# A change to a kernel

A Trainium2 kernel in Tile for eight cores. Each change is traced through the code before it is run; then its result is given, and at the end why.

## The inputs

From the reference program:

~~~python
kernel_name = 'mk_seq_preln_d1_jaxref_r8_76c04f'
_drawn_inputs = setup_float32
def setup_float32(seed: int=0):
    np.random.seed(seed)
    _w = jnp.asarray
    def _L0_attn_setup():
        import jax, jax.numpy as jnp
        import numpy as np
        D_MODEL = 128
        H = 16
        DH = D_MODEL // H
        WIN = 7
        PAD = WIN // 2
        B, L = (2, 512)
        key = jax.random.key(0)
        ks = jax.random.split(key, 12)
        s = lambda k, shape: jax.random.normal(k, shape, dtype=jnp.float32) * 0.02
        return {'x': jax.random.normal(ks[0], (B, L, D_MODEL), dtype=jnp.float32), 'wq': s(ks[1], (D_MODEL, D_MODEL)), 'wk': s(ks[2], (D_MODEL, D_MODEL)), 'wv': s(ks[3], (D_MODEL, D_MODEL)), 'wo': s(ks[4], (D_MODEL, D_MODEL)), 'bo': s(ks[5], (D_MODEL,)), 'cw1': s(ks[6], (H, 32, 1)), 'cb1': s(ks[7], (H, 32)), 'cw2': s(ks[8], (H, 32, 32)), 'cb2': s(ks[9], (H, 32)), 'cw3': s(ks[10], (H, 1, 32)), 'cb3': s(ks[11], (H, 1))}
    _L0_attn_in = _L0_attn_setup()
    def _L0_ffn_setup():
        import jax, jax.numpy as jnp
        import numpy as np
        HIDDEN = 128
        FFN = 512
        NUM_EXPERTS = 8
        TOP_K = 2
        BATCH, SEQ = (2, 256)
        key = jax.random.key(0)
        ks = jax.random.split(key, 6)
        s_h = 1.0 / np.sqrt(HIDDEN)
        s_f = 1.0 / np.sqrt(FFN)
        return {'hidden_states': jax.random.normal(ks[0], (BATCH, SEQ, HIDDEN), jnp.float32), 'gate_w': jax.random.uniform(ks[1], (HIDDEN, NUM_EXPERTS), jnp.float32, -s_h, s_h), 'gate_b': jax.random.uniform(ks[2], (NUM_EXPERTS,), jnp.float32, -s_h, s_h), 'w1': jax.random.uniform(ks[3], (NUM_EXPERTS, HIDDEN, FFN), jnp.float32, -s_h, s_h), 'w3': jax.random.uniform(ks[4], (NUM_EXPERTS, HIDDEN, FFN), jnp.float32, -s_h, s_h), 'w2': jax.random.uniform(ks[5], (NUM_EXPERTS, FFN, HIDDEN), jnp.float32, -s_f, s_f)}
    _L0_ffn_in = _L0_ffn_setup()
    _d = {'L0_attn_x': _L0_attn_in['x'], 'L0_attn_wq': _L0_attn_in['wq'], 'L0_attn_wk': _L0_attn_in['wk'], 'L0_attn_wv': _L0_attn_in['wv'], 'L0_attn_wo': _L0_attn_in['wo'], 'L0_attn_bo': _L0_attn_in['bo'], 'L0_attn_cw1': _L0_attn_in['cw1'], 'L0_attn_cb1': _L0_attn_in['cb1'], 'L0_attn_cw2': _L0_attn_in['cw2'], 'L0_attn_cb2': _L0_attn_in['cb2'], 'L0_attn_cw3': _L0_attn_in['cw3'], 'L0_attn_cb3': _L0_attn_in['cb3'], 'L0_ffn_gate_w': _L0_ffn_in['gate_w'], 'L0_ffn_gate_b': _L0_ffn_in['gate_b'], 'L0_ffn_w1': _L0_ffn_in['w1'], 'L0_ffn_w3': _L0_ffn_in['w3'], 'L0_ffn_w2': _L0_ffn_in['w2']}
    _x0 = _d['L0_attn_x']
    _d['L0_attn_x'] = jax.random.normal(jax.random.fold_in(jax.random.key(0), 1), (4, 1024, 128), dtype=_x0.dtype)
    del _x0
    return _d
def setup_float32(seed=0):
    import zlib
    import numpy as np
    out = dict(_drawn_inputs(seed))
    spreads = {}
    factors = {'L0_attn_wq': 8.0,
     'L0_attn_wk': 8.0,
     'L0_attn_wv': 2.694,
     'L0_attn_cw1': 64.0,
     'L0_attn_cb1': 64.0,
     'L0_attn_cw2': 64.0,
     'L0_attn_cb2': 64.0,
     'L0_attn_cw3': 64.0,
     'L0_ffn_gate_b': 3.245,
     'L0_attn_cb3': 8.0}
    for name, (base, spread) in spreads.items():
        noise = np.random.default_rng([zlib.crc32(name.encode()), seed]).standard_normal(out[name].shape)
        drawn = base * np.exp(spread * noise) if base else spread * noise
        out[name] = jnp.asarray(drawn.astype(out[name].dtype))
    for name, factor in factors.items():
        out[name] = (out[name] * factor).astype(out[name].dtype)
    return out
def setup_inputs():
    return {k: jnp.asarray(v).astype(jnp.bfloat16) for k, v in setup_float32(0).items()}
~~~

## The kernel

This version passes the check below. Lines that stand in the diff are not repeated here, as marked.

~~~python
from concourse import mybir
import concourse.bass as bass
from concourse.ap import AP
from concourse.libnrt import CoreAddress, get_dma_mask_from_physical, logical_to_physical_core_id
F32 = mybir.dt.float32
BF = mybir.dt.bfloat16
U32 = mybir.dt.uint32
ALU = mybir.AluOpType
ACTF = mybir.ActivationFunctionType
AX = mybir.AxisListType
ET = mybir.EngineType
P = 128
D = 128
H = 16
W = 7
T = 512
NE = 8
FF = 512
EPS = 1e-5
def input_shard_spec():
    return {"L0_attn_x": (("core_a", "core_b"), None, None)}
def win(tile_ap, start, n):
    base = tile_ap[:, start:start + n]
    return AP(base.tensor, base.offset, [list(base.ap[0]), [1, W], [1, n]])
def bc(ap, axis, n):
    a = ap.unsqueeze(axis)
    s = list(a.shape)
    s[axis] = n
    return a.to_broadcast(s)
def kernel(tc, ins, outs):
    nc = tc.nc
    out = outs[0]
    I = {k.replace("L0_attn_", "").replace("L0_ffn_", "f_"): v[(slice(None),) * len(v.shape)] for k, v in ins.items()}
    x = I["x"]
    V, S, G, PE, SP = nc.vector, nc.scalar, nc.gpsimd, nc.tensor, nc.sync
    from contextlib import ExitStack
    with ExitStack() as es:
        cst = es.enter_context(tc.sbuf_pool(name="cst", bufs=1))
# ... lines 39 to 55 stand in the diff
        V.memset(hmask[:], 1.0)
        G.affine_select(out=hmask[:, 0:1], in_=hmask[:, 0:1], pattern=[[0, 1]], compare_op=ALU.is_ge, fill=0.0, base=-3, channel_multiplier=1)
        G.affine_select(out=hmask[:, 1:2], in_=hmask[:, 1:2], pattern=[[0, 1]], compare_op=ALU.is_ge, fill=0.0, base=2, channel_multiplier=-1)
        xs = sb([P, 2, 2, D], BF, "xs")
        xr = x[0, bass.ds(half * T, T), :].rearrange("(c p j) d -> c p (j d)", p=P, c=2)
        xh = sb([6, D], BF, "xh")
        wn = sb([P, 4, D], BF, "wn")
        cw2s = sb([P, 4, 32], BF, "cw2s")
        cw1s = sb([P, 4], BF, "cw1s")
        cb1s = sb([P, 4], BF, "cb1s")
        cb2s = sb([P, 4], BF, "cb2s")
        cw3s = sb([P, 4], BF, "cw3s")
        cb3s = sb([1, H], BF, "cb3s")
        bob = sb([1, D], BF, "bob")
        gws = sb([P, NE], BF, "gws")
        gbs = sb([1, NE], BF, "gbs")
        w1s = sb([P, NE, FF], BF, "w1s")
        w3s = sb([P, NE, FF], BF, "w3s")
        w2s = sb([P, NE, 4, D], BF, "w2s")
        with nc.allow_non_contiguous_dma(reason="tiny"):
            S.dma_start(out=cw1s[:], in_=I["cw1"].rearrange("(t h) j o -> (h j) (t o)", h=4))
            S.dma_start(out=cb1s[:], in_=I["cb1"].rearrange("(t h) j -> (h j) t", h=4))
            S.dma_start(out=cw2s[:], in_=I["cw2"].rearrange("(t h) j i -> (h j) t i", h=4))
        for i, k in enumerate(("wq", "wk", "wv")):
            S.dma_start(out=wn[:, i], in_=I[k][:, :])
        for c in range(2):
            SP.dma_start(out=xs[:, c].rearrange("p j d -> p (j d)"), in_=xr[c])
        SP.dma_start(out=xh[:], in_=x[0, 509:515, :])
        with nc.allow_non_contiguous_dma(reason="tiny"):
            SP.dma_start(out=cb2s[:], in_=I["cb2"].rearrange("(t h) j -> (h j) t", h=4))
            SP.dma_start(out=cw3s[:], in_=I["cw3"].rearrange("(t h) o i -> (h i) (t o)", h=4))
        SP.dma_start(out=cb3s[:], in_=I["cb3"].rearrange("h o -> o h"))
        SP.dma_start(out=wn[:, 3], in_=I["wo"][:, :])
        for e0, e1 in ((0, 2), (2, 4), (4, 6), (6, 8)):
            SP.dma_start(out=w1s[:, e0:e1], in_=I["f_w1"][e0:e1].rearrange("e d f -> d e f"))
# ... lines 91 to 232 stand in the diff
        mx, z, den = pair([P, 2, H], F32, "mx"), pair([P, 2, W, H], F32, "z"), pair([P, 2, H], F32, "den")
        fwT, prod2 = pair([W * H, 256], BF, "fwT"), pair([P, W, 256], BF, "prod2")
        x2, xn2, xn2T, mv2 = pair([P, 2, D], F32, "x2"), pair([P, 2, D], BF, "xn2"), pair([P, 256], BF, "xn2T"), pair([P, 2, 2], F32, "mv2")
        m8, i8, oh, sel = pair([P, 2, 8], F32, "m8"), pair([P, 2, 8], U32, "i8"), pair([P, 2, 2, NE], F32, "oh"), pair([P, 2, NE], BF, "sel")
# ... lines 237 to 243 stand in the diff
                PE.matmul(w_[:, 0:N], lhsT=ones[:], rhs=bc(ones[:], 1, N), start=True, stop=True)
        def s_prod(c, h):
            t = c * 256 + h[0]
            n = h[1] - h[0]
            V.tensor_tensor(prod[c][:, :, h[0]:h[1]], bc(qT[:, t:t + n], 1, W), win(kT, t, n), ALU.mult)
        def s_sc(c, b):
            B["sc", c] = bank(b, [P, 2, W, H])
            for j in range(2):
                for w in range(W):
                    PE.matmul(B["sc", c][:, j, w], lhsT=prod[c][:, w, j * P:(j + 1) * P], rhs=hB[:], start=True, stop=True)
        def s_mx(c):
            V.tensor_reduce(mx[c][:], B["sc", c][:].rearrange("p j w h -> p j h w"), AX.X, ALU.max)
        def s_z(c):
            V.tensor_tensor(z[c][:], B["sc", c][:], bc(mx[c][:], 2, W), ALU.subtract)
        def s_ee(c):
            S.activation(ee[c][:], z[c][:], ACTF.Exp, scale=float(8.0 ** -0.5))
        def s_u2(c):
            V.tensor_tensor(u2[c][:], bc(ee[c][:].rearrange("p j w h -> p j (w h)"), 1, 2), bc(conn2[:].rearrange("p k w h -> p k (w h)"), 2, 2), ALU.mult)
        def s_den(c):
            V.tensor_reduce(den[c][:], u2[c][:, 1].rearrange("p j (w h) -> p j h w", w=W), AX.X, ALU.add)
        def s_rec(c):
            V.reciprocal(den[c][:], den[c][:])
        def s_fw(c):
            V.tensor_tensor(fw[c][:], u2[c][:, 0].rearrange("p j (w h) -> p j w h", w=W), bc(den[c][:], 2, W), ALU.mult)
        def s_pft(c, b):
            B["pft", c] = bank(b, [W * H, 2, P], BF)
            for j in range(2):
                PE.transpose(B["pft", c][:, j], fw[c][:, j].rearrange("p w h -> p (w h)"), idb[:])
        def s_fwT(c):
            S.copy(fwT[c][:], B["pft", c][:].rearrange("q j p -> q (j p)"))
        def s_pa(c, b):
            B["pa", c] = bank(b, [P, 2, D])
            for j in range(2):
                PE.matmul(B["pa", c][:, j], lhsT=idb[:], rhs=xs[:, c, j], start=(j == 0), stop=False, skip_group_check=True)
                PE.matmul(B["pa", c][:, j], lhsT=ones[0:1, :], rhs=bob[:], start=False, stop=False, skip_group_check=True)
        def s_pf(c, g, b):
            B["pf", c, g] = bank(b, [P, 2, 256])
            for w in range(2 * g, min(2 * g + 2, W)):
                PE.matmul(B["pf", c, g][:, w - 2 * g], lhsT=esel[:, w], rhs=fwT[c][:], start=True, stop=True)
        def s_fx(c, g):
            n = min(2, W - 2 * g)
            fx = hp.tile([P, 2, 256], BF, name="fx")
            S.copy(fx[:, 0:n], B["pf", c, g][:, 0:n])
            B["pf", c, g] = fx
        def s_p2(c, g):
            n = min(2, W - 2 * g)
            V.tensor_tensor(prod2[c][:, 2 * g:2 * g + n], B["pf", c, g][:, 0:n], win(vT, c * 256, 256)[:, 2 * g:2 * g + n], ALU.mult)
        def s_proj(c, g):
            for w in range(2 * g, min(2 * g + 2, W)):
                for j in range(2):
                    PE.matmul(B["pa", c][:, j], lhsT=prod2[c][:, w].rearrange("d (p j) -> d j p", j=2)[:, j], rhs=wT[:, 3], start=False, stop=(w == W - 1), skip_group_check=True)
        def s_stats(c):
            sts = [wk.tile([P, 6], F32, name="lnst", bufs=4) for _ in range(2)]
            for j in range(2):
                V.bn_stats(sts[j][:], B["pa", c][:, j])
            for j in range(2):
                V.bn_aggr(mv2[c][:, j], sts[j][:])
        def s_rstd(c):
            B["rs", c] = rstd(mv2[c], 2)
        def s_apply(c):
            for j in range(2):
                lnapply(xn2[c][:, j], B["pa", c][:, j], mv2[c][:, j, 0:1], B["rs", c][:, j:j + 1])
        def s_x2(c):
            S.copy(x2[c][:], B["pa", c][:])
        def s_pt(c, b):
            B["pt", c] = bank(b, [P, 2, P], BF)
            for j in range(2):
                PE.transpose(B["pt", c][:, j], xn2[c][:, j], idb[:])
        def s_xn2T(c):
            S.copy(xn2T[c][:], B["pt", c][:].rearrange("d j p -> d (j p)"))
        def s_pg(c, b):
            B["pg", c] = bank(b, [P, 2, NE])
            for j in range(2):
                PE.matmul(B["pg", c][:, j], lhsT=ones[0:1, :], rhs=gbs[:], start=True, stop=False)
                PE.matmul(B["pg", c][:, j], lhsT=xn2T[c][:, j * P:(j + 1) * P], rhs=gws[:], start=False, stop=True)
        def s_top(c):
            for j in range(2):
                V.max(m8[c][:, j], B["pg", c][:, j])
            for j in range(2):
                V.max_index(i8[c][:, j], m8[c][:, j], B["pg", c][:, j])
        def s_sel(c):
            V.tensor_tensor(oh[c][:], bc(bc(io8[:], 1, 2), 1, 2), bc(i8[c][:, :, 0:2].rearrange("p j k -> p k j"), 3, NE), ALU.is_equal)
            V.tensor_tensor(sel[c][:], oh[c][:, 0], oh[c][:, 1], ALU.add)
        def s_pp(c, b):
            pp = B["pp", c] = bank(b, [P, 2, NE])
            PE.matmul(pp[:, 0], lhsT=utri[:], rhs=sel[c][:, 0], start=True, stop=True)
            PE.matmul(pp[:, 1], lhsT=ones[:], rhs=sel[c][:, 0], start=True, stop=False)
            PE.matmul(pp[:, 1], lhsT=utri[:], rhs=sel[c][:, 1], start=False, stop=True)
        def s_posm(c):
            V.tensor_tensor(posm[c][:], B["pp", c][:], sel[c][:], ALU.mult)
        def s_G(c, j):
            V.tensor_tensor(Gt[c][:, j], io1[:], bc(posm[c][:, j], 1, P), ALU.is_equal)
        def s_gw(c):
            G.tensor_tensor(dl[c][:], m8[c][:, :, 0], m8[c][:, :, 1], ALU.subtract)
            S.activation(th[c][:], dl[c][:], ACTF.Tanh, scale=0.5)
            G.tensor_scalar(ww[c][:, 0], th[c][:], 0.5, 0.5, ALU.mult, ALU.add)
            G.tensor_scalar(ww[c][:, 1], th[c][:], -0.5, 0.5, ALU.mult, ALU.add)
            G.tensor_tensor(oh[c][:], oh[c][:], bc(ww[c][:], 3, NE), ALU.mult)
            G.tensor_tensor(cw[c][:], oh[c][:, 0], oh[c][:, 1], ALU.add)
        def s_C(c, j):
            G.tensor_tensor(Ct[c][:, j], Gt[c][:, j], bc(cw[c][:, j], 1, P), ALU.mult)
        def s_px(c, j, bs):
            for q in range(2):
                if j == 0:
                    B["px", c, q] = bank(bs[q], [P, P, 4])
                PE.matmul(B["px", c, q][:], lhsT=xn2[c][:, j], rhs=Gt[c][:, j, :, 4 * q:4 * q + 4], start=(j == 0), stop=(j == 1))
        def s_xg(c, q):
            S.copy(xg[c][:, 4 * q:4 * q + 4], B["px", c, q][:].rearrange("d s e -> d e s"))
        def s_pct(c, j, b):
            B["pct", c, j] = bank(b, [P, NE, P], BF)
            for k in range(NE):
                PE.transpose(B["pct", c, j][:, k], Ct[c][:, j, :, k], idb[:])
        def s_CT(c, j):
            S.copy(CT[c][:, j], B["pct", c, j][:])
        def m_up(k):
            c, e = k // NE, k % NE
            p1 = bank(k % 2, [P, 4, P])
            p3 = bank(2 + k % 2, [P, 4, P])
            for f in range(4):
                PE.matmul(p1[:, f], lhsT=w1s[:, e].rearrange("d (p c) -> d c p", c=4)[:, f], rhs=xg[c][:, e], start=True, stop=True)
            for f in range(4):
                PE.matmul(p3[:, f], lhsT=w3s[:, e].rearrange("d (p c) -> d c p", c=4)[:, f], rhs=xg[c][:, e], start=True, stop=True)
            s1 = hp.tile([P, 4, P], BF, name="s1")
            S.activation(s1[:], p1[:], ACTF.Silu)
            B["hh", k] = hp.tile([P, 4, P], BF, name="hh")
            V.tensor_tensor(B["hh", k][:], s1[:], p3[:], ALU.mult)
        def m_down(k, b):
            c, e = k // NE, k % NE
            if e % 4 == 0:
                B["ys"] = bank(b, [P, 4, P])
            for f in range(4):
                PE.matmul(B["ys"][:, e % 4], lhsT=B["hh", k][:, f], rhs=w2s[:, e, f], start=(f == 0), stop=(f == 3))
        def s_ysb(c, e0, e1):
            S.copy(ysb[c][:, e0:e1], B["ys"][:, e0 % 4:(e1 - 1) % 4 + 1])
        def s_yp(c, b):
            B["yp", c] = bank(b, [P, 2, D])
        def s_scat(c, e0, e1):
            for e in range(e0, e1):
                for j in range(2):
                    PE.matmul(B["yp", c][:, j], lhsT=CT[c][:, j, e], rhs=ysb[c][:, e], start=(e == 0 and j == 0), stop=(e == NE - 1), skip_group_check=True)
        def s_mine(c):
            V.tensor_tensor(mines[c][:], B["yp", c][:], x2[c][:], ALU.add)
        ordered = dict(engines={ET.PE, ET.Activation, ET.DVE, ET.Pool})
        def send(c):
            mine = mines[c]
            for arm in tc.SwitchCoreId([ET.Pool, ET.SP], n=128):
                r = arm.logical % 8
                base = arm.logical - r
                dst = logical_to_physical_core_id(base, 0)
                if r == 0:
                    if c == 0:
                        cc.wait_entry_barrier(synchronizes=[every[:]])
                    G.tensor_copy(every[:, 0, c], mine[:])
                    tot = sum(bin(get_dma_mask_from_physical(logical_to_physical_core_id(base + q, 0), dst)).count("1") for q in range(1, 8))
                    cc.wait_inc(cc.sems[c], tot, acquire=[every[:, :, c]])
                    SP.dma_start(out=of[c], in_=every[:, :, c].rearrange("p r j d -> p r (j d)"))
                else:
                    me = logical_to_physical_core_id(arm.logical, 0)
# ... lines 402 to 547 stand in the diff
            s_scat(1, 6, 8)
            s_mine(1)
        send(1)
~~~

## The check

Each version is built for the chip and then run in the instruction-level simulator with its race detector on. The run must end, and the outputs must be finite and agree with the reference within bounds. A version can fail by a data race, a semaphore race, a deadlock, NaN or inf, wrong values, a read of memory that it has not written, or a refusal by the build. The simulator fills memory that was never written with NaN and refuses most reads of bytes that still belong to an earlier tile. Tile gives a tile its slot at its first write; tiles of one tag take their slots in the order in which the code first writes them, while other ready work may be reordered; a deadlock over slots is found when the kernel is built.

## Change 1, to the kernel above

~~~diff
--- before.py
+++ after.py
@@ -39,17 +39,10 @@
         wk = es.enter_context(tc.sbuf_pool(name="wk", bufs=2))
         hp = es.enter_context(tc.sbuf_pool(name="hp", bufs=4))
         ps = es.enter_context(tc.tile_pool(name="ps", bufs=1, space=bass.MemoryType.PSUM))
-        def after(later, earlier):
-            tc.add_manual_dep(later.ins, earlier.ins.name,
-                              mybir.DependencyInfo(mybir.DependencyClass.NoSync, mybir.DependencyReason.DATA), reason="issue order")
         def sb(shape, dt, name):
             return cst.tile(shape, dt, name=name)
         def bank(b, shape, dt=F32):
             return ps.tile(shape, dt, name="bank%d" % b, tag="bank%d" % b)
-        turn = [0, 0, 0, 0]
-        def psb(c, shape, dt=F32):
-            turn[c] ^= 1
-            return bank(2 * c + turn[c], shape, dt)
         half = SP.partition_id() % 2
         halfv = V.partition_id() % 2
         hmask = sb([6, 2], F32, "hmask")
@@ -91,142 +84,58 @@
             SP.dma_start(out=w3s[:, e0:e1], in_=I["f_w3"][e0:e1].rearrange("e d f -> d e f"))
             SP.dma_start(out=w2s[:, e0:e1].rearrange("p e c d -> p e (c d)"),
                          in_=I["f_w2"][e0:e1].rearrange("e (p c) d -> p e (c d)", c=4))
-        ones = sb([P, P], BF, "ones")
-        V.memset(ones[:], 1.0)
-        esel = sb([W * H, W, P], BF, "esel")
-        V.memset(esel[:].rearrange("q w d -> q (w d)"), 1.0)
-        idb = sb([P, P], BF, "idb")
-        G.affine_select(out=idb[:], in_=ones[:], pattern=[[-1, P]], compare_op=ALU.is_equal, fill=0.0, base=0, channel_multiplier=1)
-        tl = sb([P, 1], F32, "tl")
-        S.activation(tl[:], ones[:, 0:1], ACTF.Gelu)
-        mhalf = sb([P, 5], F32, "mhalf")
-        V.memset(mhalf[:], -0.5)
-        G.affine_select(out=esel[:].rearrange("q w (h d) -> q w h d", d=8), in_=esel[:].rearrange("q w (h d) -> q w h d", d=8),
-                        pattern=[[-16, W], [-1, H], [0, 8]], compare_op=ALU.is_equal, fill=0.0, base=0, channel_multiplier=1)
-        hB = sb([P, H], BF, "hB")
-        G.affine_select(out=hB[:], in_=ones[:, 0:H], pattern=[[-8, H]], compare_op=ALU.is_ge, fill=0.0, base=0, channel_multiplier=1)
-        G.affine_select(out=hB[:], in_=hB[:], pattern=[[8, H]], compare_op=ALU.is_ge, fill=0.0, base=7, channel_multiplier=-1)
-        m4 = sb([P, 4], BF, "m4")
-        G.affine_select(out=m4[:], in_=ones[:, 0:4], pattern=[[-32, 4]], compare_op=ALU.is_ge, fill=0.0, base=0, channel_multiplier=1)
-        pool0 = G.affine_select(out=m4[:], in_=m4[:], pattern=[[32, 4]], compare_op=ALU.is_ge, fill=0.0, base=31, channel_multiplier=-1)
-        posi = sb([P, P], mybir.dt.int32, "posi")
-        G.iota(posi[:], pattern=[[1, P]], base=0, channel_multiplier=0)
-        pos = sb([P, W], F32, "pos")
-        V.tensor_scalar(pos[:], posi[:, 0:W], 1.0 / 6.0, None, ALU.mult)
-        hI = sb([6, 6], BF, "hI")
-        V.tensor_scalar(hI[:], idb[0:6, 0:6], hmask[:, bass.ds(halfv, 1)], None, ALU.mult)
-        bd = sb([P, 4, P], BF, "bd")
-        V.memset(bd[:].rearrange("p a b -> p (a b)"), 0.0)
-        mv1 = sb([P, 5, 2], F32, "mv1")
-        V.memset(mv1[:], 1.0)
         def stats(dst, src, rows=P):
             st = wk.tile([P, 6], F32, name="lnst", bufs=4)
             V.bn_stats(st[:rows], src)
             V.bn_aggr(dst, st[:rows])
-        rs_last = []
         def rstd(mv, n):
             rs = wk.tile([P, n], F32, name="lnrs%d" % n)
-            after(G.tensor_scalar(rs[:], mv[:, :, 1], EPS, 1.0, ALU.add, ALU.mult), pool0)
-            rs_last.append(G.tensor_tensor(rs[:], rs[:], mhalf[:, 0:n], ALU.pow))
+            G.tensor_scalar(rs[:], mv[:, :, 1], EPS, 1.0, ALU.add, ALU.mult)
+            G.tensor_tensor(rs[:], rs[:], mhalf[:, 0:n], ALU.pow)
             return rs
-        for c in range(2):
-            for j in range(2):
-                stats(mv1[:, 2 * c + j], xs[:, c, j])
-        stats(mv1[0:6, 4], xh[:], rows=6)
-        rs1 = rstd(mv1, 5)
-        def aft0(i):
-            after(i, rs_last[0])
-        aft0(G.dma_start(out=bob[:], in_=I["bo"].unsqueeze(0)))
-        aft0(G.dma_start(out=gws[:], in_=I["f_gate_w"][:, :]))
-        aft0(G.dma_start(out=gbs[:], in_=I["f_gate_b"].unsqueeze(0)))
-        for h in range(4):
-            r = slice(32 * h, 32 * h + 32)
-            V.transpose(out=bd[r, :, r], in_=cw2s[r, :, :])
+        B = {}
+        def lnapply(dst, src, mv, rs):
+            return V.tensor_scalar(dst, src, mv, rs, ALU.subtract, ALU.mult)
         g1 = sb([P, 4, W], F32, "g1")
-        V.tensor_tensor(g1[:], bc(cw1s[:], 2, W), bc(pos[:], 1, 4), ALU.mult)
-        V.tensor_tensor(g1[:], g1[:], bc(cb1s[:], 2, W), ALU.add)
         h1c = sb([P, 4, W], BF, "h1c")
-        S.activation(h1c[:], g1[:], ACTF.Gelu)
-        pc2 = psb(0, [P, 4, W])
-        for t in range(4):
-            pc2i = PE.matmul(pc2[:, t], lhsT=bd[:, t], rhs=h1c[:, t], start=True, stop=True)
         g2 = sb([P, 4, W], F32, "g2")
-        g2i = V.tensor_tensor(g2[:], pc2[:], bc(cb2s[:], 2, W), ALU.add)
         h2c = sb([P, 4, W], F32, "h2c")
-        S.activation(h2c[:], g2[:], ACTF.Gelu)
         warm = sb([P, 1], F32, "warm")
-        S.activation(warm[:], h2c[:, 0, 0:1], ACTF.Exp)
         cw3m = sb([P, 4, 4], BF, "cw3m")
-        V.tensor_tensor(cw3m[:], bc(cw3s[:], 2, 4), bc(m4[:], 1, 4), ALU.mult)
         gm = sb([P, W, 4, 4], BF, "gm")
-        V.tensor_tensor(gm[:], bc(h2c[:].rearrange("p t w -> p w t"), 3, 4), bc(cw3m[:], 1, W), ALU.mult)
-        pc3 = psb(1, [P, W, H])
-        PE.matmul(pc3[:], lhsT=ones[:], rhs=gm[:].rearrange("p w t h -> p (w t h)"), start=True, stop=False)
-        PE.matmul(pc3[:], lhsT=ones[0:1, :], rhs=bc(cb3s[:], 1, W), start=False, stop=True)
         cmx = sb([P, H], F32, "cmx")
-        V.tensor_reduce(cmx[:], pc3[:].rearrange("p w h -> p h w"), AX.X, ALU.max)
         cz = sb([P, W, H], F32, "cz")
-        V.tensor_tensor(cz[:], pc3[:], bc(cmx[:], 1, W), ALU.subtract)
-        S.activation(cz[:], cz[:], ACTF.Exp)
         csum = sb([P, H], F32, "csum")
-        V.tensor_reduce(csum[:], cz[:].rearrange("p w h -> p h w"), AX.X, ALU.add)
-        V.reciprocal(csum[:], csum[:])
         conn2 = sb([P, 2, W, H], BF, "conn2")
-        V.tensor_tensor(cz[:], cz[:], bc(csum[:], 1, W), ALU.mult)
-        V.tensor_copy(conn2[:, 0], cz[:])
-        V.tensor_scalar(conn2[:, 1], cz[:], 1e-9, None, ALU.add)
         wT = sb([P, 4, D], BF, "wT")
-        pw = psb(2, [P, 3, D], BF)
-        for i in range(3):
-            PE.transpose(pw[:, i], wn[:, i], idb[:])
-        S.copy(wT[:, 0:3], pw[:, 0:3])
         xnT = sb([P, T + 6], BF, "xnT")
         qT = sb([P, T], BF, "qT")
         kT = sb([P, T + 6], BF, "kT")
         vT = sb([P, T + 6], BF, "vT")
-        def lnapply(dst, src, mv, rs, eng=None):
-            return (eng or V).tensor_scalar(dst, src, mv, rs, ALU.subtract, ALU.mult)
         xnh = sb([6, D], BF, "xnh")
-        for c in range(2):
-            xn = wk.tile([P, 2, D], BF, name="xn1")
-            for j in range(2):
-                lnB = lnapply(xn[:, j], xs[:, c, j], mv1[:, 2 * c + j, 0:1], rs1[:, 2 * c + j:2 * c + j + 1])
-                if c == 1:
-                    after(lnB, g2i)
-            pt = psb(2 + c, [P, 2, P], BF)
-            for j in range(2):
-                after(PE.transpose(pt[:, j], xn[:, j], idb[:]), pc2i)
-            V.tensor_copy(xnT[:, 3 + c * 256:3 + (c + 1) * 256].rearrange("d (p j) -> d j p", j=2), pt[:])
-        lnapply(xnh[:], xh[:], mv1[0:6, 4, 0:1], rs1[0:6, 4:5])
-        pth = psb(0, [P, 6])
-        PE.matmul(pth[:], lhsT=xnh[:], rhs=hI[:], start=True, stop=True)
-        V.tensor_copy(xnT[:, 0:3], pth[:, 0:3])
-        V.tensor_copy(xnT[:, T + 3:T + 6], pth[:, 3:6])
-        for c in range(2):
-            o, n = c * 262, 262 - c * 6
-            pk = psb(2 + c, [P, n])
-            PE.matmul(pk[:], lhsT=wT[:, 1], rhs=xnT[:, o:o + n], start=True, stop=True)
-            V.tensor_copy(kT[:, o:o + n], pk[:])
-            pq = psb(2 + c, [P, 256])
-            PE.matmul(pq[:], lhsT=wT[:, 0], rhs=xnT[:, 3 + c * 256:3 + (c + 1) * 256], start=True, stop=True)
-            S.copy(qT[:, c * 256:(c + 1) * 256], pq[:])
-        for c in range(2):
-            o, n = c * 262, 262 - c * 6
-            pv = psb(2 + c, [P, n])
-            PE.matmul(pv[:], lhsT=wT[:, 2], rhs=xnT[:, o:o + n], start=True, stop=True)
-            S.copy(vT[:, o:o + n], pv[:])
+        xn1 = [sb([P, 2, D], BF, "xn1%d" % c) for c in range(2)]
         utri = sb([P, P], BF, "utri")
-        aft0(G.affine_select(out=utri[:], in_=ones[:], pattern=[[1, P]], compare_op=ALU.is_ge, fill=0.0, base=0, channel_multiplier=-1))
         io8 = sb([P, NE], F32, "io8")
-        aft0(G.tensor_copy(io8[:], posi[:, 0:NE]))
         io1 = sb([P, P, NE], BF, "io1")
-        after(G.iota(io1[:], pattern=[[1, P], [0, NE]], base=1, channel_multiplier=0, allow_small_or_imprecise_dtypes=True), rs_last[0])
-        pwo = psb(1, [P, D], BF)
-        PE.transpose(pwo[:], wn[:, 3], idb[:])
-        S.copy(wT[:, 3], pwo[:])
         every = sb([P, 8, 2, 2, D], BF, "every")
         cc = es.enter_context(tc.collective(replica_groups=[list(range(8))], shared_outs=[every[:]], sems=2))
         of = out.rearrange("b s d -> (b s) d").rearrange("(r c p j) d -> c p r (j d)", p=P, r=8, c=2)
+        def p_xn1(c):
+            for j in range(2):
+                lnapply(xn1[c][:, j], xs[:, c, j], mv1[:, 2 * c + j, 0:1], rs1[:, 2 * c + j:2 * c + j + 1])
+        def p_pt(c, b):
+            B["p", c] = bank(b, [P, 2, P], BF)
+            for j in range(2):
+                PE.transpose(B["p", c][:, j], xn1[c][:, j], idb[:])
+        def p_xnT(c, eng):
+            eng(xnT[:, 3 + c * 256:3 + (c + 1) * 256].rearrange("d (p j) -> d j p", j=2), B["p", c][:])
+        def p_mm(i, c, b):
+            o, n = (3 + c * 256, 256) if i == 0 else (c * 262, 262 - c * 6)
+            B["m", i, c] = bank(b, [P, n])
+            PE.matmul(B["m", i, c][:], lhsT=wT[:, i], rhs=xnT[:, o:o + n], start=True, stop=True)
+        def p_ev(i, c, eng):
+            o, n = (c * 256, 256) if i == 0 else (c * 262, 262 - c * 6)
+            eng((qT, kT, vT)[i][:, o:o + n], B["m", i, c][:])
         def pair(shape, dt, name):
             return [sb(shape, dt, "%s%d" % (name, c)) for c in range(2)]
         prod, ee, u2, fw = pair([P, W, 256], BF, "prod"), pair([P, 2, W, H], BF, "ee"), pair([P, 2, 2, W * H], BF, "u2"), pair([P, 2, W, H], BF, "fw")
@@ -237,7 +146,6 @@
         posm, Gt, Ct = pair([P, 2, NE], BF, "posm"), pair([P, 2, P, NE], BF, "Gt"), pair([P, 2, P, NE], BF, "Ct")
         dl, th, ww, cw = pair([P, 2], F32, "dl"), pair([P, 2], F32, "th"), pair([P, 2, 2], F32, "ww"), pair([P, 2, NE], BF, "cw")
         xg, ysb, CT, mines = pair([P, NE, P], BF, "xg"), pair([P, NE, P], BF, "ysb"), pair([P, 2, NE, P], BF, "CT"), pair([P, 2, D], BF, "mine")
-        B = {}
         def warm_pe(n, b, N=4):
             w_ = bank(b, [P, 4, P])
             for _ in range(n):
@@ -402,146 +310,243 @@
                     pa_ = CoreAddress.from_physical(dst)
                     cc.remote_dma(every[:, r, c], mine[:], remote_sem=cc.sems[c], pid=pa_.pnc, routing_id=pa_.rid,
                                   dma_engine_mask=get_dma_mask_from_physical(me, dst))
+        A_, V_ = S.copy, V.tensor_copy
         with tc.manual_schedule(**ordered):
+            ones = sb([P, P], BF, "ones")
+            V.memset(ones[:], 1.0)
+            esel = sb([W * H, W, P], BF, "esel")
+            V.memset(esel[:].rearrange("q w d -> q (w d)"), 1.0)
+            idb = sb([P, P], BF, "idb")
+            G.affine_select(out=idb[:], in_=ones[:], pattern=[[-1, P]], compare_op=ALU.is_equal, fill=0.0, base=0, channel_multiplier=1)
+            tl = sb([P, 1], F32, "tl")
+            S.activation(tl[:], ones[:, 0:1], ACTF.Gelu)
+            mhalf = sb([P, 5], F32, "mhalf")
+            V.memset(mhalf[:], -0.5)
+            G.affine_select(out=esel[:].rearrange("q w (h d) -> q w h d", d=8), in_=esel[:].rearrange("q w (h d) -> q w h d", d=8),
+                            pattern=[[-16, W], [-1, H], [0, 8]], compare_op=ALU.is_equal, fill=0.0, base=0, channel_multiplier=1)
+            hB = sb([P, H], BF, "hB")
+            G.affine_select(out=hB[:], in_=ones[:, 0:H], pattern=[[-8, H]], compare_op=ALU.is_ge, fill=0.0, base=0, channel_multiplier=1)
+            G.affine_select(out=hB[:], in_=hB[:], pattern=[[8, H]], compare_op=ALU.is_ge, fill=0.0, base=7, channel_multiplier=-1)
+            m4 = sb([P, 4], BF, "m4")
+            G.affine_select(out=m4[:], in_=ones[:, 0:4], pattern=[[-32, 4]], compare_op=ALU.is_ge, fill=0.0, base=0, channel_multiplier=1)
+            G.affine_select(out=m4[:], in_=m4[:], pattern=[[32, 4]], compare_op=ALU.is_ge, fill=0.0, base=31, channel_multiplier=-1)
+            posi = sb([P, P], mybir.dt.int32, "posi")
+            G.iota(posi[:], pattern=[[1, P]], base=0, channel_multiplier=0)
+            pos = sb([P, W], F32, "pos")
+            hI = sb([6, 6], BF, "hI")
+            bd = sb([P, 4, P], BF, "bd")
+            V.memset(bd[:].rearrange("p a b -> p (a b)"), 0.0)
+            mv1 = sb([P, 5, 2], F32, "mv1")
+            V.memset(mv1[:], 1.0)
+            warm_pe(7, 4)
+            for c in range(2):
+                for j in range(2):
+                    stats(mv1[:, 2 * c + j], xs[:, c, j])
+            stats(mv1[0:6, 4], xh[:], rows=6)
+            rs1 = rstd(mv1, 5)
+            pw = bank(5, [P, 3, D], BF)
+            for i in range(3):
+                PE.transpose(pw[:, i], wn[:, i], idb[:])
+            V.tensor_scalar(pos[:], posi[:, 0:W], 1.0 / 6.0, None, ALU.mult)
+            V.tensor_tensor(g1[:], bc(cw1s[:], 2, W), bc(pos[:], 1, 4), ALU.mult)
+            V.tensor_tensor(g1[:], g1[:], bc(cb1s[:], 2, W), ALU.add)
+            S.activation(h1c[:], g1[:], ACTF.Gelu)
+            for h in range(4):
+                r = slice(32 * h, 32 * h + 32)
+                V.transpose(out=bd[r, :, r], in_=cw2s[r, :, :])
+            A_(wT[:, 0:3], pw[:, 0:3])
+            V.tensor_scalar(hI[:], idb[0:6, 0:6], hmask[:, bass.ds(halfv, 1)], None, ALU.mult)
+            pc2 = bank(0, [P, 4, W])
+            for t in range(4):
+                PE.matmul(pc2[:, t], lhsT=bd[:, t], rhs=h1c[:, t], start=True, stop=True)
+            V.tensor_tensor(g2[:], pc2[:], bc(cb2s[:], 2, W), ALU.add)
+            S.activation(h2c[:], g2[:], ACTF.Gelu)
+            V.tensor_tensor(cw3m[:], bc(cw3s[:], 2, 4), bc(m4[:], 1, 4), ALU.mult)
+            S.activation(warm[:], h2c[:, 0, 0:1], ACTF.Exp)
+            p_xn1(0)
+            p_xn1(1)
+            p_pt(0, 2)
+            G.dma_start(out=bob[:], in_=I["bo"].unsqueeze(0))
+            lnapply(xnh[:], xh[:], mv1[0:6, 4, 0:1], rs1[0:6, 4:5])
+            p_xnT(0, V_)
+            p_pt(1, 3)
+            pth = bank(0, [P, 6])
+            PE.matmul(pth[:], lhsT=xnh[:], rhs=hI[:], start=True, stop=True)
+            p_xnT(1, A_)
+            p_mm(0, 0, 2)
+            V_(xnT[:, 0:3], pth[:, 0:3])
+            V_(xnT[:, T + 3:T + 6], pth[:, 3:6])
+            p_ev(0, 0, A_)
+            p_mm(1, 0, 6)
+            V.tensor_tensor(gm[:], bc(h2c[:].rearrange("p t w -> p w t"), 3, 4), bc(cw3m[:], 1, W), ALU.mult)
+            p_ev(1, 0, V_)
+            p_mm(0, 1, 7)
+            p_mm(1, 1, 1)
+            p_ev(0, 1, A_)
+            p_ev(1, 1, A_)
+            pc3 = bank(5, [P, W, H])
+            PE.matmul(pc3[:], lhsT=ones[:], rhs=gm[:].rearrange("p w t h -> p (w t h)"), start=True, stop=False)
+            PE.matmul(pc3[:], lhsT=ones[0:1, :], rhs=bc(cb3s[:], 1, W), start=False, stop=True)
             s_prod(0, (0, 256))
+            G.dma_start(out=gws[:], in_=I["f_gate_w"][:, :])
+            G.dma_start(out=gbs[:], in_=I["f_gate_b"].unsqueeze(0))
+            V.tensor_reduce(cmx[:], pc3[:].rearrange("p w h -> p h w"), AX.X, ALU.max)
+            V.tensor_tensor(cz[:], pc3[:], bc(cmx[:], 1, W), ALU.subtract)
+            S.activation(cz[:], cz[:], ACTF.Exp)
+            p_mm(2, 0, 2)
+            p_ev(2, 0, A_)
             s_sc(0, 4)
-            warm_pe(6, 3)
+            p_mm(2, 1, 3)
+            pwo = bank(0, [P, D], BF)
+            PE.transpose(pwo[:], wn[:, 3], idb[:])
+            warm_pe(5, 7)
             s_mx(0)
             s_z(0)
             s_ee(0)
+            p_ev(2, 1, A_)
+            A_(wT[:, 3], pwo[:])
+            V.tensor_reduce(csum[:], cz[:].rearrange("p w h -> p h w"), AX.X, ALU.add)
+            V.reciprocal(csum[:], csum[:])
+            G.tensor_tensor(cz[:], cz[:], bc(csum[:], 1, W), ALU.mult)
+            G.tensor_copy(conn2[:, 0], cz[:])
+            G.tensor_scalar(conn2[:, 1], cz[:], 1.0, 1e-9, ALU.mult, ALU.add)
+            G.affine_select(out=utri[:], in_=ones[:], pattern=[[1, P]], compare_op=ALU.is_ge, fill=0.0, base=0, channel_multiplier=-1)
+            G.tensor_copy(io8[:], posi[:, 0:NE])
+            G.iota(io1[:], pattern=[[1, P], [0, NE]], base=1, channel_multiplier=0, allow_small_or_imprecise_dtypes=True)
             s_prod(1, (0, 128))
             s_u2(0)
             s_den(0)
             s_rec(0)
             s_fw(0)
+            s_prod(1, (128, 256))
             s_pft(0, 5)
             s_fwT(0)
-            s_prod(1, (128, 256))
             s_pa(0, 4)
+            s_sc(1, 6)
             for g, b in enumerate((0, 2, 1, 3)):
                 s_pf(0, g, b)
-            s_sc(1, 6)
+            s_mx(1)
+            s_z(1)
+            s_fx(0, 1)
+            s_ee(1)
             s_p2(0, 0)
-            s_fx(0, 1)
+            s_p2(0, 1)
             s_proj(0, 0)
-            s_p2(0, 1)
+            s_fx(0, 3)
+            S.activation(warm[:], ee[1][:, 0, 0, 0:1], ACTF.Silu)
+            s_p2(0, 2)
             s_proj(0, 1)
-            s_p2(0, 2)
-            s_fx(0, 3)
+            s_p2(0, 3)
             s_proj(0, 2)
-            s_p2(0, 3)
             s_proj(0, 3)
-            s_mx(1)
+            warm_pe(4, 7)
+            s_u2(1)
             s_stats(0)
-            warm_pe(8, 3)
             s_rstd(0)
-            s_z(1)
-            s_ee(1)
+            s_den(1)
+            s_x2(0)
+            s_rec(1)
+            s_fw(1)
+            s_pft(1, 7)
+            s_fwT(1)
             s_apply(0)
             s_pt(0, 5)
-            s_u2(1)
+            s_pa(1, 6)
+            s_pf(1, 0, 7)
             s_xn2T(0)
-            S.activation(warm[:], ee[1][:, 0, 0, 0:1], ACTF.Silu)
-            s_den(1)
             s_pg(0, 0)
-            warm_pe(3, 3)
-            s_rec(1)
+            s_fx(1, 0)
+            s_pf(1, 1, 3)
+            s_p2(1, 0)
             s_top(0)
             s_sel(0)
             s_pp(0, 1)
-            s_fw(1)
-            s_x2(0)
+            s_proj(1, 0)
+            s_fx(1, 1)
+            s_pf(1, 2, 2)
+            s_p2(1, 1)
             s_posm(0)
-            s_pft(1, 7)
             s_G(0, 0)
+            s_fx(1, 2)
+            s_proj(1, 1)
+            s_pf(1, 3, 7)
+            s_G(0, 1)
+            s_gw(0)
             s_px(0, 0, (4, 5))
-            s_gw(0)
-            s_fwT(1)
-            s_G(0, 1)
+            s_fx(1, 3)
+            s_p2(1, 2)
+            s_p2(1, 3)
+            s_px(0, 1, (4, 5))
+            s_xg(0, 0)
+            s_proj(1, 2)
+            s_proj(1, 3)
+            s_xg(0, 1)
+            s_stats(1)
+            s_rstd(1)
             s_C(0, 0)
-            s_px(0, 1, (4, 5))
-            s_pa(1, 6)
-            s_pf(1, 0, 7)
-            s_xg(0, 0)
-            s_fx(1, 0)
-            s_xg(0, 1)
+            s_C(0, 1)
             for k in range(13):
                 m_up(k)
+                if k >= 2:
+                    m_down(k - 2, (4, 5, 4, 5)[(k - 2) // 4])
                 if k == 0:
-                    s_p2(1, 0)
-                    s_pf(1, 1, 7)
-                    s_fx(1, 1)
-                    s_proj(1, 0)
+                    s_x2(1)
                 if k == 1:
-                    s_p2(1, 1)
-                    s_pf(1, 2, 7)
-                    s_fx(1, 2)
-                    s_pf(1, 3, 5)
-                    s_fx(1, 3)
-                    s_proj(1, 1)
-                if k >= 2:
-                    m_down(k - 2, (4, 4, 6, 4)[(k - 2) // 4])
+                    s_apply(1)
                 if k == 2:
-                    s_p2(1, 2)
-                    s_p2(1, 3)
-                    s_proj(1, 2)
-                    s_proj(1, 3)
-                if k == 3:
-                    s_stats(1)
-                    s_rstd(1)
-                    s_C(0, 1)
-                if k == 4:
-                    s_apply(1)
-                    s_pct(0, 0, 5)
                     s_pt(1, 7)
                     s_xn2T(1)
-                    s_CT(0, 0)
+                if k == 3:
+                    s_pg(1, 5)
+                    s_top(1)
+                    s_gw(1)
+                if k == 4:
+                    s_sel(1)
+                    s_pp(1, 7)
                 if k == 5:
-                    s_pg(1, 7)
-                    s_top(1)
-                    s_x2(1)
+                    s_posm(1)
+                    s_G(1, 0)
+                    s_G(1, 1)
+                    s_C(1, 0)
+                    s_C(1, 1)
                     s_ysb(0, 0, 4)
                 if k == 6:
-                    s_sel(1)
-                    s_pp(1, 7)
-                    s_pct(0, 1, 5)
-                    s_posm(1)
-                    s_CT(0, 1)
-                    s_gw(1)
-                if k == 6:
-                    s_G(1, 0)
                     s_px(1, 0, (6, 7))
-                if k == 7:
-                    s_G(1, 1)
                     s_px(1, 1, (6, 7))
                     s_xg(1, 0)
+                if k == 7:
                     s_xg(1, 1)
-                    s_C(1, 0)
-                    s_C(1, 1)
                 if k == 8:
-                    s_yp(0, 5)
+                    s_pct(0, 0, 6)
+                    s_CT(0, 0)
+                if k == 9:
+                    s_pct(0, 1, 7)
+                    s_CT(0, 1)
+                if k == 10:
+                    s_ysb(0, 4, 8)
+                    s_yp(0, 6)
                     s_scat(0, 0, 4)
-                if k == 9:
-                    s_ysb(0, 4, 8)
                 if k == 11:
+                    s_pct(1, 0, 7)
+                    s_CT(1, 0)
+                if k == 12:
                     s_scat(0, 4, 8)
                     s_mine(0)
-                    s_pct(1, 0, 7)
-                    s_CT(1, 0)
         send(0)
         with tc.manual_schedule(**ordered):
             for k in range(13, 18):
                 if k < 16:
                     m_up(k)
-                m_down(k - 2, (4, 4, 6, 4)[(k - 2) // 4])
+                m_down(k - 2, (4, 5, 4, 5)[(k - 2) // 4])
                 if k == 13:
+                    s_pct(1, 1, 7)
                     s_ysb(1, 0, 4)
-                    s_pct(1, 1, 7)
+                if k == 14:
                     s_CT(1, 1)
                 if k == 15:
-                    s_yp(1, 5)
+                    s_yp(1, 6)
                     s_scat(1, 0, 4)
-                if k == 15:
+                if k == 16:
                     s_ysb(1, 4, 6)
             s_scat(1, 4, 6)
             s_ysb(1, 6, 8)
~~~

### Trace

1. The diff in order.
 - Pools: `after`, `turn` and `psb` go. PSUM tiles now come only from `bank(b, ...)`, one slot per tag `bank0` to `bank7`.
 - Setup: constants, LN statistics, conv table, transposes and q/k/v move into `manual_schedule` as `p_xn1`, `p_pt`, `p_xnT`, `p_mm`, `p_ev`. `rstd` loses its manual dependencies. `xn1` becomes two constant tiles. `B = {}` moves up.
 - Pool takes over `cz *= csum` and both `conn2` writes.
 - Attention order: chunk 1 moves earlier and banks change.
 - Main loop: `m_down` stands directly after `m_up`, with banks `(4, 5, 4, 5)`. `s_pct`, `s_ysb`, `s_yp` and `s_scat` move to other trips. `s_yp` uses bank 6.
 - Tail: `s_pct(1,1,7)` at k=13, `s_CT(1,1)` at 14, `s_ysb(1,4,6)` at 16.

2. Do the moved names exist before use? `p_xn1` reads `mv1` and `rs1`, and `p_pt` reads `idb`. All are assigned in the `kernel` scope inside the first `manual_schedule`, before the first call `p_xn1(0)`. `warm_pe(7, 4)` reads `ones`, memset at the top of the block. `mhalf` is memset before `rstd(mv1, 5)`. No printed line still uses `after`, `aft0` or `psb`. This closes.

3. Who writes the setup data before its first read? `pos` comes from `posi`, after the iota. `h1c` needs `g1`, and `bd` is memset, then filled by four 32-row transposes before the `pc2` matmuls. `wT[:, 0:3]` is copied before `p_mm(0, 0, 2)`. k and v of chunk 0 read xnT columns 0 to 261, and 262 columns from 0 include the halo 0:3 and columns 259 to 261 of chunk 1. `p_mm(1, 0, 6)` stands after `p_xnT(1, A_)` and after the `V_(xnT[:, 0:3], ...)` line, so all are written. `p_mm(0, 0, 2)` needs 3 to 258 only. `wT[:, 3]` is copied before `s_proj(0, 0)`. `conn2` is written by Pool before `s_u2(0)`. These close on ordinary tracked dependencies.

4. Are the Pool operands legal? The Trainium skill's PSUM page says GpSimd cannot touch PSUM. `cz`, `csum` and `conn2` are SBUF tiles, and `cz` was taken out of `pc3` by V. Closed.

5. Can a slot deadlock arise, a tag's next tile being first written before the last reader of the earlier one in the fixed engine order?
 - Bank 0: `pc2` (read by g2), `pth` (two V copies), `pwo` (read by the `wT[:, 3]` copy), `pf(0,0)` (p2), `pg(0)` (top), then `m_up(0)`.
 - Bank 1: `m 1,1`, `pf(0,2)`, `pp(0)` (posm), `m_up(1)`.
 - Bank 2: `p 0`, `m 0,0`, `m 2,0`, `pf(0,1)`, `pf(1,2)`, `m_up(0)` p3.
 - Bank 3: `p 1`, `m 2,1`, `pf(0,3)`, `pf(1,1)`, `m_up(1)` p3.
 - Bank 6: `m 1,0`, `sc 1`, `pa 1` until `s_apply(1)` at k=1, `px` at 6, `pct(0,0)` at 8, `yp(0)` from 10 to `s_mine(0)` at 12, `yp(1)` at 15.
 - Bank 7: `pft`, `pf(1,0)`, `pf(1,3)`, `pt` at 2, `pp` at 4, `px` at 6 (read at 7), `pct` at 9, 11, 13.
 Every reader shown stands before the next first write. Banks 4 and 5 follow in step 6.

6. Banks 4 and 5 in the loop. Bank 4: the `warm_pe(7, 4)` tile (no reader), `sc 0`, `pa 0` (last read `s_apply(0)`), `px 0,0` (read by `s_xg(0, 0)`), then `ys` at k=2. Bank 5: `pw`, `pc3`, `pft 0`, `pt 0`, `px 0,1`, `pg 1` at k=3 (read by `s_top(1)` in that trip), then `ys` at k=6. No cycle by slots here. But `s_ysb` holds no tile of its own: it reads whatever `B["ys"]` names at the call. Does each call still meet the right tile?

7. `m_down` says `if e % 4 == 0: B["ys"] = bank(b, [P, 4, P])`, called as `m_down(k - 2, (4, 5, 4, 5)[(k - 2) // 4])` before the `if k == ...` lines.
 - k=2: m_down(0), e=0, a new tile in bank 4.
 - k=5: m_down(3), e=3 fills slice 3; then `s_ysb(0, 0, 4)` reads slices 0 to 3 of that tile. Right.
 - k=6: m_down(4), e=4, a new tile in bank 5. k=9: m_down(7) fills its slice 3.
 - k=10: m_down(8), c=1, e=0, index 8//4=2, so a new tile in bank 4 replaces `B["ys"]`, and the four matmuls write slice 0 only.
 - Still k=10: `s_ysb(0, 4, 8)` copies `B["ys"][:, 0:4]` of this new tile. Slices 1, 2 and 3 get their first write from m_down(9), (10), (11) at k=11, 12, 13.
 The removed order had this copy at k=9, directly after m_down(7).

8. What does that read find? Bank 4 took its new tile at m_down(8)'s first matmul. Slices 1 to 3, 384 of the 512 fp32 columns, are unwritten under the new tile, and their bytes are those of the earlier chunk-0 tile. The copy cannot slip behind m_down(9). Nor would a delay help: the copy precedes m_down(9) in the code, so a dependency holds that later write behind the read, not the reverse. The read of another tile's bytes is therefore met on every schedule.

9. Remaining `ys` reads: k=13 does m_down(11), then `s_ysb(1, 0, 4)`, a full tile. At k=14 m_down(12) opens bank 5. At k=16 m_down(14) has filled slices 0 to 2, and `s_ysb(1, 4, 6)` reads 0 and 1. After k=17 slices 2 and 3 are read. These are sound.

10. `CT(0)` halves are written at k=8 and 9, before `s_scat(0, 0, 4)` at 10; `CT(1, 1)` at 14 precedes the scatter at 15. `yp` in bank 6 begins with a start matmul whose zero region, by the Trainium skill's PSUM page, is the whole bank in the quadrants written, so the j=1 half overwrites. Neither adds a fault.

11. Weighing: names, slots, engine rules and setup order hold in the printed lines. The rebinding of `B["ys"]` at k=10 is certain, and the first thing it produces is a read of three unwritten slices in bank 4. Wrong expert outputs for chunk 0 would come only behind that refused read. The expected failure is the read of memory that still belongs to another tile.

Verdict before the run: it reads memory that it has not written, or goes out of bounds (chance of passing: 2 in 100).

### Result

The version read memory that it had not written, or went out of bounds.

~~~text
concourse.bass_interp.WorkerFailure: Worker process crashed during simulation: 1 (exit code 1), 2 (exit code 1), 3 (exit code 1), 4 (exit code 1), 5 (exit code 1), 6 (exit code 1), 7 (exit code 1), 8 (exit code 1)
Worker 1 raised RuntimeError: Attempt to read data for sbuf tensor oh1_211 (id: 76) accessed memory that's uninitialized
(The other workers' errors are in this exception's `raised`, and on stderr.)
~~~

## Trying a fix

Worker 1 reports an unwritten read of SBUF tensor `oh1_211`, the chunk-1 tile `oh[1]`; the text prints worker 1's error only. `s_gw(1)` multiplies `oh[c]` in place, and `oh[1]` has one producer, the `is_equal` in `s_sel(1)`. The change calls `s_gw(1)` at k == 3 and `s_sel(1)` at k == 4, so the read precedes the write; the removed order had both at k == 6, `s_sel(1)` first. A repair must put `s_gw(1)` after `s_sel(1)` and before `s_C(1, 0)` at k == 5, which reads `cw[1]`. The end of k == 4 does so and keeps the early selection. The same slip stands in steps 7 and 8: `s_ysb(0, 4, 8)` runs after `m_down(8)` rebinds `B["ys"]`. It belongs at k == 9, after `m_down(7)`.

~~~diff
--- before.py
+++ after.py
@@ -500,8 +500,8 @@
                     s_pg(1, 5)
                     s_top(1)
-                    s_gw(1)
                 if k == 4:
                     s_sel(1)
                     s_pp(1, 7)
+                    s_gw(1)
                 if k == 5:
                     s_posm(1)
@@ -523,6 +523,6 @@
                     s_pct(0, 1, 7)
                     s_CT(0, 1)
+                    s_ysb(0, 4, 8)
                 if k == 10:
-                    s_ysb(0, 4, 8)
                     s_yp(0, 6)
                     s_scat(0, 0, 4)
~~~

`s_sel(1)` now writes `oh[1]` and takes `sel[1]` from it before the in-place multiply, and `cw[1]` is ready before `s_C(1, 0)`. The chunk-0 copy meets the full bank 5 tile at k == 9, before `s_scat(0, 4, 8)` at 12. No tile or bank is added, and no slot cycle appears in the recounted banks. The remaining risk is another fault in the large reordering, hidden behind the first crash. Chance of passing: 86 in 100.

The patched version passed the check.

The run confirms that both hunks together pass; the patched version was not run on a chip. No run tested the `s_ysb(0, 4, 8)` hunk alone. Both moves cure orders that the code shows to be wrong. They give up the change's k == 3 place for `s_gw(1)` and k == 10 place for the copy. By the code, moving `s_sel(1)` to k == 3, ahead of `s_gw(1)`, would also do (not run). "`oh[1]` has one producer" is false: `s_gw(1)` writes it too. `is_equal` must write it first, as it does in the removed and the patched order; in the change `s_gw(1)` came first.

## Why change 1 failed

A tracked dependency follows code order: a read placed before the first write waits for nothing, and that write must wait behind the read. `s_sel(1)` ahead of `s_gw(1)` protected the multiply before the change, and the copy at k=9 protected `B["ys"]`.

A chip would be harmed as well: `cw[1]` is summed inside `s_gw(1)` from whatever bytes lay in `oh[1]` times the gate weights, so chunk 1's combine weights are wrong (not run).

The trace in hindsight. The right class was reached by a wrong cause: the message names `oh1`, not the `ys` tile. Step 7 decided the forecast; its fault is real, met later in code, and the patched version no longer has it.

Step 3, asking "Who writes the setup data before its first read?", never took `s_gw(1)` at k=3 against `s_sel(1)` at k=4, though both are printed; nor did any other step.

Step 11 is false in "The expected failure is the read of memory that still belongs to another tile": the read that failed is of a tile not yet written. "setup order hold" names only setup, so it stands. Step 8's "384 of the 512 fp32 columns" recounts correctly: 3 × 128. The runs settle nothing on step 8's stale slices. Step 5's bank 7 list leaves out the `p_mm(0, 1, 7)` tile and the tiles of `warm_pe` there; the one is read by `p_ev(0, 1, A_)` before the next first write and the others have no reader, so no slot cycle follows.

To carry over. When stage calls are redistributed over loop trips, list for each call every tile it reads, in-place operands included, and see that the calls that write the parts it reads stand before it; do this also for stage names whose body is unchanged, and for shared dictionary keys that a later call rebinds.
